# A change to a kernel

A Trainium2 kernel in raw Bass for eight cores. Each change is traced through the code before it is run; then its result is given, and at the end why.

## The inputs

From the reference program:

~~~python
kernel_name = 'mk_prb_d1_jaxref_1024_65b510'
def setup_inputs(seed: int = 0):
    np.random.seed(seed)
    _w = jnp.asarray
    def _L0_attn_setup():
        import jax, jax.numpy as jnp
        import numpy as np
        B, L, H, I, K, G = (2, 4096, 1024, 2048, 4, 8)
        EPS = 1e-05
        def _layernorm(x, g, b):
            m = x.mean(-1, keepdims=True)
            v = jnp.var(x, axis=-1, keepdims=True)
            return (x - m) * jax.lax.rsqrt(v + EPS) * g + b
        key = jax.random.key(seed)
        ks = jax.random.split(key, 8)
        s = 0.02
        return {'hidden_states': jax.random.normal(ks[0], (B, L, H), jnp.float32), 'in_proj_w': jax.random.normal(ks[1], (2 * I, H), jnp.float32) * s, 'conv_w': jax.random.normal(ks[2], (I, I // G, K), jnp.float32) * s, 'conv_b': jax.random.normal(ks[3], (I,), jnp.float32) * s, 'ln_g': jnp.ones((I,), jnp.float32), 'ln_b': jnp.zeros((I,), jnp.float32), 'fc_w': jax.random.normal(ks[4], (H, I), jnp.float32) * s, 'fc_b': jnp.zeros((H,), jnp.float32), 'cproj_w': jax.random.normal(ks[5], (I, H), jnp.float32) * s, 'cproj_b': jnp.zeros((I,), jnp.float32), 'out_w': jax.random.normal(ks[6], (H, I), jnp.float32) * s}
    _L0_attn_in = _L0_attn_setup()
    def _L0_ffn_setup():
        import jax, jax.numpy as jnp
        import numpy as np
        D_IN, D_HID = (1024, 4096)
        def _ternary(key, shape):
            return jax.random.randint(key, shape, -1, 2).astype(jnp.float32)
        def _tlin(x, w, s):
            return jnp.einsum('bsi,oi->bso', x, w) * s
        key = jax.random.key(seed)
        ks = jax.random.split(key, 12)
        inv = lambda fan: 1.0 / np.sqrt(fan).astype(np.float32)
        return {'x': jax.random.normal(ks[0], (4, 2048, D_IN), dtype=jnp.float32), 'w1_w': _ternary(ks[1], (D_HID, D_IN)), 'w1_s': jax.random.uniform(ks[2], (D_HID,), dtype=jnp.float32) * inv(D_IN), 'w2_w': _ternary(ks[3], (D_HID, D_IN)), 'w2_s': jax.random.uniform(ks[4], (D_HID,), dtype=jnp.float32) * inv(D_IN), 'h1_w': _ternary(ks[5], (D_HID, D_HID)), 'h1_s': jax.random.uniform(ks[6], (D_HID,), dtype=jnp.float32) * inv(D_HID), 'h2_w': _ternary(ks[7], (D_HID, D_HID)), 'h2_s': jax.random.uniform(ks[8], (D_HID,), dtype=jnp.float32) * inv(D_HID), 'w3_w': _ternary(ks[9], (D_IN, D_HID)), 'w3_s': jax.random.uniform(ks[10], (D_IN,), dtype=jnp.float32) * inv(D_HID)}
    _L0_ffn_in = _L0_ffn_setup()
    _d = {
        "L0_attn_hidden_states": _L0_attn_in["hidden_states"],
        "L0_attn_in_proj_w": _L0_attn_in["in_proj_w"],
        "L0_attn_conv_w": _L0_attn_in["conv_w"],
        "L0_attn_conv_b": _L0_attn_in["conv_b"],
        "L0_attn_ln_g": _L0_attn_in["ln_g"],
        "L0_attn_ln_b": _L0_attn_in["ln_b"],
        "L0_attn_fc_w": _L0_attn_in["fc_w"],
        "L0_attn_fc_b": _L0_attn_in["fc_b"],
        "L0_attn_cproj_w": _L0_attn_in["cproj_w"],
        "L0_attn_cproj_b": _L0_attn_in["cproj_b"],
        "L0_attn_out_w": _L0_attn_in["out_w"],
        "L0_ffn_w1_w": _L0_ffn_in["w1_w"],
        "L0_ffn_w1_s": _L0_ffn_in["w1_s"],
        "L0_ffn_w2_w": _L0_ffn_in["w2_w"],
        "L0_ffn_w2_s": _L0_ffn_in["w2_s"],
        "L0_ffn_h1_w": _L0_ffn_in["h1_w"],
        "L0_ffn_h1_s": _L0_ffn_in["h1_s"],
        "L0_ffn_h2_w": _L0_ffn_in["h2_w"],
        "L0_ffn_h2_s": _L0_ffn_in["h2_s"],
        "L0_ffn_w3_w": _L0_ffn_in["w3_w"],
        "L0_ffn_w3_s": _L0_ffn_in["w3_s"],
    }
    _x0 = _d["L0_attn_hidden_states"]
    _d["L0_attn_hidden_states"] = jax.random.normal(jax.random.fold_in(jax.random.key(seed), 1), (2, 8192, 1024), dtype=_x0.dtype)
    del _x0
    return _d
~~~

## The kernel

This version passes the check below. Parts that the changes do not touch are left out, as marked.

~~~python
import contextlib
import numpy as np
import concourse.bass as bass
import concourse.mybir as mybir
from concourse.bass_utils import run_bass_kernel_spmd
F32 = mybir.dt.float32
BF16 = mybir.dt.bfloat16
AF = mybir.ActivationFunctionType
ALU = mybir.AluOpType
B = 2
SEQ = 8192
H = 1024
I = 2048
FH = 4096
KTAP = 4
NCORE = 8
HC = H // 128
IC = I // 128
FC = FH // 128
# ... lines 20 to 31 left out
def vec128(v):
    return np.ascontiguousarray(np.asarray(v).reshape(-1, 128).T)
P_CONVB, P_LNG, P_LNB, P_FCB, P_CPB = 0, 16, 32, 48, 56
P_W1S, P_W2S, P_H1S, P_H2S = 72, 104, 136, 168
HALO = 128
T = 1024
NT = 512
NP = 2
TOK = NP * T
SLOT = 8192
WSLOT = 2048
A0, A1, A2, B0, B1, B2, T1, T2, T3, T4 = [j * SLOT for j in range(10)]
RING = 10 * SLOT
BF_END = RING + 8 * WSLOT
WX, WY, WZ, WV, WW = (0, 6), (1, 4), (2, 5), 3, 7
W3_RING = (1, 2, 0, 3, 7, 4, 5, 6)
# ... lines 48 to 64 stand in the diff
    base = 224 * p + 1
    if which == "P1":
        return base if j == 0 else base + 7 * (j - 1) + 5
    order = QUAD_ORDER_16 if j == 16 else QUAD_ORDER
    step = order.index(which) + 1
    if j == 31 and step > 5:
        step -= 1
    return base + 7 * j + step
def prod_bank(q):
    return (0, 4, 5, 6)[(q - 1) % 4]
W3_BANK = (1, 2, 3, 7, 0, 4, 5, 6)
def panel_bank(m, col):
    if m == 31:
        return (1, 2, 3, 7)[col]
    return 4 * (0 if m == 0 else (m - 1) % 2) + col
def build_program():
    nc = bass.Bass("TRN2", target_bir_lowering=False)
    def din(name, shape):
        return nc.dram_tensor(name, shape, F32, kind="ExternalInput").ap()
# ... lines 84 to 94 left out
    params_d = din("params", [128, 200])
# ... lines 96 to 98 left out
    out_d = nc.dram_tensor("out", [TOK, H], F32, kind="ExternalOutput").ap()
    scr_d = nc.dram_tensor("scr", [TOK, H], F32, kind="Internal").ap()
    c12_d = nc.dram_tensor("c12", [2 * NP, 128, 16, NT], BF16, kind="Internal").ap()
    w3b_d = nc.dram_tensor("w3b", [FC, 128, H], BF16, kind="Internal").ap()
    es = contextlib.ExitStack()
    ab = es.enter_context(nc.sbuf_tensor("ab", [128, BF_END], BF16))
    af = es.enter_context(nc.sbuf_tensor("af", [128, 6 * 512], F32))
    stg = es.enter_context(nc.sbuf_tensor("stg", [128, 2 * 512], BF16))
    params = es.enter_context(nc.sbuf_tensor("params_s", [128, 200], F32))
    consts = es.enter_context(nc.sbuf_tensor("consts_s", [128, 8], F32))
# ... lines 109 to 114 stand in the diff
    bn6 = es.enter_context(nc.sbuf_tensor("bn6", [128, 12], F32))
    nc.const_aps.register(F32, EPS, consts[:, 0:1])
    nc.const_aps.register(F32, 0.0, consts[:, 1:2])
    nc.const_aps.register(F32, 1.0, consts[:, 2:3])
    bk = [es.enter_context(nc.psum_tensor(f"bk{j}", [128, 512], F32)) for j in range(8)]
    def el(base, n):
        return ab[:, base:base + n]
    def el32(base, n):
# ... lines 123 to 130 stand in the diff
        return el(T3 + k * T + t * NT, NT)
    def hn(k, t):
        return el(B0 + k * T + t * NT, NT)
    def u_t(k, t):
        return el(A2 + k * T + t * NT, NT)
    def hh(m, t):
        base = (A0, T2)[t] if m < 16 else (A1, A2)[t]
        return el(base + (m % 16) * NT, NT)
    def act_out(layer, quarter, m):
        return el(((B0, B1, B2) if layer == 0 else (A0, A1, A2))[quarter] + m * NT, NT)
    def act_in(layer, quarter, k):
        return el(((A0, A1, A2) if layer == 0 else (B0, B1, B2))[quarter] + k * NT, NT)
    def act_in_range(layer, quarter, c0, c1):
        return el(((A0, A1, A2) if layer == 0 else (B0, B1, B2))[quarter] + c0 * NT, (c1 - c0) * NT)
    def tq(base, c0, c1):
        return el(base + c0 * NT, (c1 - c0) * NT)
    def wslot(s):
        return el(RING + s * WSLOT, WSLOT)
# ... lines 149 to 154 left out
    def row(r):
        return af[:, r * 512:(r + 1) * 512]
# ... lines 157 to 168 left out
    def part(q, t, low):
        return el(T1 + 4096 + (4 * q + 2 * t + low) * 512, 512)
    def xstage(p, i):
        return el32(B0 + i * 2048, 1024) if p == 0 and i < 8 else el32(T1 + (i % 2) * 2048, 1024)
    def xnt(idx):
        return el(T1 + 4096 + (idx % 4) * 1024, 1024)
    def sem(name):
        return es.enter_context(nc.semaphore(name))
    def sems(name, n):
        return [sem(f"{name}{j}") for j in range(n)]
    d_ones, d_ident, d_params, d_consts = sem("d_ones"), sem("d_ident"), sem("d_params"), sem("d_consts")
    d_x = sems("d_x", 9)
    d_w = sems("d_w", 8)
    d_w3b = sems("d_w3b", 8)
    d_w3c = sem("d_w3c")
    d_ow = sems("d_ow", 8)
    d_xr, d_scr = sems("d_xr", 3), sems("d_scr", 3)
# ... lines 186 to 191 stand in the diff
    t_w1, t_w2, a_sil, v_hh = sem("t_w1"), sem("t_w2"), sem("a_sil"), sem("v_hh")
    t_fc, a_u, t_cp, v_rc = sem("t_fc"), sem("a_u"), sem("t_cp"), sem("v_rc")
    t_out, v_att = sem("t_out"), sem("v_att")
    t_p = sem("t_p")
    v_s1, v_s2, v_s3, v_s4 = sem("v_s1"), sem("v_s2"), sem("v_s3"), sem("v_s4")
    v_t1, v_t2, v_t3, v_t4 = sem("v_t1"), sem("v_t2"), sem("v_t3"), sem("v_t4")
    v_u2, v_u4, v_c11, v_c22 = sem("v_u2"), sem("v_u4"), sem("v_c11"), sem("v_c22")
    v_c21, v_c12 = sem("v_c21"), sem("v_c12")
    a_p1, a_c11, a_c22, a_c21, a_c12 = sem("a_p1"), sem("a_c11"), sem("a_c22"), sem("a_c21"), sem("a_c12")
    t_w3k, t_w3, v_w3 = sem("t_w3k"), sem("t_w3"), sem("v_w3")
# ... lines 202 to 212 left out
    def ring_count(p, i):
        return 16 * (p * loads_per_pass(i % 8) + i // 8 + 1)
# ... lines 215 to 221 left out
    block = es.enter_context(nc.Block())
    @block.gpsimd
    def _(gpsimd):
        def load(i, p, src):
            gpsimd.dma_start(out=wslot(i % 8), in_=src).then_inc(d_w[i % 8], 16)
        def load2(i, p, src):
            gpsimd.dma_start(out=wslot(i % 8).rearrange("p (c f) -> p c f", c=2),
                             in_=src.rearrange("c p f -> p c f")).then_inc(d_w[i % 8], 16)
        gpsimd.dma_start(out=identb[:, :], in_=identf_d).then_inc(d_ident, 16)
        for p in range(NP):
# ... lines 232 to 240 stand in the diff
                s, kind = divmod(i, 3)
                if i >= 8:
                    a1_done(i - 8)
                elif p > 0:
                    gpsimd.wait_ge(t_w3k, 16 * (2 * p - 1) + 2 * W3_RING.index(i) + 2)
                if p == 0 and i == 1:
                    gpsimd.wait_ge(d_x[3], 16)
                if kind == 0:
                    load2(i, p, inproj_d[2 * s:2 * s + 2])
                elif kind == 1:
# ... lines 251 to 257 left out
                    a1_done(16 + m)
                else:
                    gpsimd.wait_ge(t_w2, 64 * p + 2 * (m - 8) + 2)
                load(R_W12A + m, p, w12_d[m])
            for m in range(HC):
                gpsimd.wait_ge(t_w2, 64 * p + 2 * (m + NA - 8) + 2)
# ... lines 264 to 270 stand in the diff
                                 in_=outw_d[2 * i:2 * i + 2].rearrange("c p f -> p c f")).then_inc(d_ow[i], 16)
            for i in range(8):
                gpsimd.wait_ge(t_fc, 16 * p + 8 + i + 1)
                load2(R_CP + i, p, cproj_d[2 * i:2 * i + 2])
            for m in range(NA, FC):
                if m < NA + 8:
# ... lines 277 to 280 left out
            def load_h(s, j, half, low):
                hd = h1_d if j < 16 else h2_d
                mm = j % 16 + (16 if low else 0)
                gpsimd.dma_start(out=wpan(s, 16), in_=hd[mm, :, half * 16:half * 16 + 16, :]).then_inc(d_w[s], 16)
# ... lines 285 to 340 left out
    def _(sync):
# ... lines 342 to 345 left out
        def rows_of(p, o):
            tc, half = divmod(o, 2)
# ... lines 348 to 353 left out
        for p in range(NP):
            def load_xr(o):
                rr, cc = rows_of(p, o)
                sync.dma_start(out=row(o % 3), in_=x_d[HALO + rr.start:HALO + rr.stop, cc]).then_inc(d_xr[o % 3], 16)
            if p > 0:
                sync.wait_ge(v_w3, 16 * p)
            for o in range(3):
                load_xr(o)
            for o in range(16):
                rr, cc = rows_of(p, o)
                sync.wait_ge(v_att, 16 * p + o + 1)
                sync.dma_start(out=scr_d[rr, cc], in_=row(3 + o % 3)).then_inc(d_scr[o % 3], 16)
                if o + 3 < 16:
                    load_xr(o + 3)
            for layer in range(2):
                ly = 2 * p + layer
                for m in range(15):
                    st = ly * 15 + m
                    sync.wait_ge(a_c12, 16 * ly + m + 1)
                    sync.dma_start(out=c12_d[ly, :, m, :], in_=stg[:, (st % 2) * 512:(st % 2) * 512 + 512]).then_inc(
# ... lines 374 to 383 left out
            sync.dma_start(out=el32(T3, 1024), in_=w3sb_d).then_inc(d_w3s, 16)
            def load_acc(o):
                rr, cc = rows_of(p, o)
                sync.dma_start(out=row(o % 3), in_=scr_d[rr, cc]).then_inc(d_acc[o % 3], 16)
# ... lines 388 to 399 left out
            for o in range(16):
                rr, cc = rows_of(p, o)
                sync.wait_ge(v_w3, 16 * p + o + 1)
                sync.dma_start(out=out_d[rr, cc], in_=row(3 + o % 3)).then_inc(d_out[o % 3], 16)
# ... lines 404 to 408 left out
        for r in range(3):
            sync.wait_ge(d_out[r], 16 * NP * (6 if r == 0 else 5))
    @block.tensor
    def _(tensor):
        def xpose(p, i):
            idx = 9 * p + i
            bank = 4 + i % 4 if p == 0 else W3_BANK[i % 4]
# ... lines 416 to 421 left out
            elif i < 4:
                tensor.wait_ge(v_w3, 16 * (p - 1) + i + 1)
            else:
                tensor.wait_ge(a_xn, 9 + i - 3)
            dst = bk[bank][:, :].bitcast(BF16)
            for k in range(HC):
# ... lines 428 to 447 stand in the diff
                tensor.wait_ge(a_xn, 9 * p + 4 * (t + 1))
            tile_bank_free(p, n)
            pan = wslot(li % 8).rearrange("p (c k m) -> p c k m", c=2, k=HC)
            for k in range(HC):
                ins = tensor.matmul(bk[n % 3][:, :], pan[:, ch, k, :], xn(k, t), start=(k == 0), stop=(k == HC - 1))
            ins.then_inc(t_a, 1)
        def halo(s):
            li = 3 * s
            if s == 0:
                tensor.wait_ge(a_xn, 9)
            else:
                tensor.wait_ge(a_halo, s)
            pan = wslot(li % 8).rearrange("p (c k m) -> p c k m", c=2, k=HC)
            for ch in range(2):
                for k in range(HC):
# ... lines 463 to 483 stand in the diff
            else:
                tensor.wait_ge(v_w3, 16 * p)
            for r in range(4):
                q, t = divmod(r, 2)
                tensor.wait_ge(v_split, 4 * p + r + 1)
                for low in range(2):
                    ins = tensor.matmul(bk[4 + r][:, :], onesb[:, :], part(q, t, low), start=(low == 0), stop=(low == 1))
                ins.then_inc(t_st, 1)
        def panel(p, m):
            li = ring_of_panel(m)
            tensor.wait_ge(d_w[li % 8], ring_count(p, li))
            pan = wslot(li % 8).rearrange("p (c k m) -> p c k m", c=2, k=HC)
            for col in range(4):
                w, t = divmod(col, 2)
                bank = panel_bank(m, col)
                if m == 1 and col == 2:
# ... lines 500 to 508 stand in the diff
                    tensor.wait_ge(v_att, 16 * p + (8 if m == NA else 12) + col + 1)
                elif m == 31:
                    tensor.wait_ge(v_hh, 64 * p + (60, 59, 60, 62)[col])
                elif m == 1:
                    tensor.wait_ge(v_hh, 64 * p + t + 1)
                else:
                    tensor.wait_ge(v_hh, 64 * p + 2 * (m - 2) + t + 1)
                for k in range(HC):
                    ins = tensor.matmul(bk[bank][:, :], pan[:, w, k, :], xn(k, t), start=(k == 0), stop=(k == HC - 1))
                ins.then_inc(t_w1 if w == 0 else t_w2, 1)
        def fc(p, f):
            t, m = divmod(f, 8)
            li = R_FC + m
            bank = (4 + f) % 8
            if t == 0:
                tensor.wait_ge(d_w[li % 8], ring_count(p, li))
# ... lines 525 to 532 left out
            for k in range(IC):
                ins = tensor.matmul(bk[bank][:, :], wpan(li % 8, IC)[:, k, :], hn(k, t), start=(k == 0), stop=(k == IC - 1))
            ins.then_inc(t_fc, 1)
        def cproj(p, c):
            m, t = divmod(c, 2)
            li = R_CP + m // 2
            bank = (4 + c) % 8
            if c % 4 == 0:
                tensor.wait_ge(d_w[li % 8], ring_count(p, li))
# ... lines 542 to 547 left out
            pan = wslot(li % 8).rearrange("p (c k m) -> p c k m", c=2, k=HC)
            for k in range(HC):
                ins = tensor.matmul(bk[bank][:, :], pan[:, m % 2, k, :], u_t(k, t), start=(k == 0), stop=(k == HC - 1))
            ins.then_inc(t_cp, 1)
        def out_proj(p):
            for o in range(16):
                tc, half = divmod(o, 2)
# ... lines 555 to 560 left out
                for kc in range(IC):
# ... lines 562 to 564 left out
                    ins = tensor.matmul(bk[(4 + o) % 8][:, :],
                                        hn(kc, tc // 4)[:, (tc % 4) * 128:(tc % 4) * 128 + 128],
                                        outw(kc // 2)[:, c0:c0 + 512], start=(kc == 0), stop=(kc == IC - 1))
                ins.then_inc(t_out, 1)
        def product(p, j, which, s, src, ready=None):
            q = prod(p, j, which)
            bank = prod_bank(q)
            for k in range(16):
# ... lines 573 to 576 left out
                ins = tensor.matmul(bk[bank][:, :], wpan(s, 16)[:, k, :], src(k), start=(k == 0), stop=(k == 15))
            ins.then_inc(t_p, 1)
# ... lines 579 to 592 left out
        def p6(p, j):
            g = 32 * p + j
            first = j % 16 == 0
# ... lines 596 to 604 left out
        def p5(p, j):
            g = 32 * p + j
            first = j % 16 == 0
# ... lines 608 to 622 left out
        def quad(p, j):
            g = 32 * p + j
            layer = j // 16
            first = j % 16 == 0
# ... lines 627 to 652 left out
        def w3_mm(t, b, kc):
            tcl, half = divmod(b, 2)
            if kc < 16:
                src = el((A0, T2)[t] + kc * NT + tcl * 128, 128)
            else:
                src = el((A1, A2)[t] + (kc - 16) * NT + tcl * 128, 128)
            c0 = (kc % 2) * H + half * 512
            return tensor.matmul(bk[W3_BANK[b]][:, :], src, w3pair(kc // 2)[:, c0:c0 + 512], start=(kc == 0), stop=(kc == FC - 1))
        def w3(p):
            for t in range(2):
                for kc in range(16):
                    if t == 0 and kc % 2 == 0:
                        s = W3_RING[kc // 2]
                        tensor.wait_ge(d_w[s], w3_count(p, s))
# ... lines 667 to 670 left out
                    for b in range(8):
# ... lines 672 to 676 left out
                        if kc == 0 and t == 1:
                            tensor.wait_ge(v_w3, 16 * p + b + 1)
# ... lines 679 to 683 left out
                        ins = w3_mm(t, b, kc)
                    ins.then_inc(t_w3k, 1)
                for b in range(8):
                    for kc in range(16, FC):
# ... lines 688 to 692 left out
                        ins = w3_mm(t, b, kc)
                    ins.then_inc(t_w3, 1)
                    if t == 0 and p + 1 < NP and b >= 2:
                        xpose(p + 1, b - 2)
                if t == 0 and p + 1 < NP:
# ... lines 698 to 701 left out
        for p in range(NP):
            for s in range(9):
                if s < 8:
                    for i in range(8):
                        if p == 0 and s == 0 and i in (1, 2, 3):
                            xpose(0, 2 + 2 * i)
                            if i < 3:
                                xpose(0, 3 + 2 * i)
                        if p == 0 and s == 0 and i == 4:
                            pass
                        in_proj(p, s, i)
# ... lines 713 to 720 stand in the diff
                fc(p, f)
            for c in range(32):
                cproj(p, c)
            out_proj(p)
            for m in range(NA, 31):
                panel(p, m)
# ... lines 727 to 732 left out
    def _(scalar):
        def rstd(p, i):
# ... lines 735 to 737 left out
            scalar.activation(statr[:, i:i + 1], statmv[:, 2 * i + 1:2 * i + 2], AF.Ln, bias=EPS, scale=1.0)
            scalar.drain()
            scalar.activation(statr[:, i:i + 1], statr[:, i:i + 1], AF.Exp, bias=0.0, scale=-0.5).then_inc(a_rstd, 1)
        def xn_out(p, i):
            bank = 4 + i % 4 if p == 0 else W3_BANK[i % 4]
            scalar.wait_ge(t_xp, 9 * p + i + 1)
            src = bk[bank][:, :].bitcast(BF16).rearrange("p (k n) -> p k n", k=HC)
            if i < 8:
                dst = el(B2, 8 * T).rearrange("p (k n) -> p k n", k=HC)[:, :, i * 128:(i + 1) * 128]
                scalar.activation(dst, src, AF.Copy, bias=0.0, scale=1.0).then_inc(a_xn, 1)
            else:
                dst = xnh[:, :].rearrange("p (k n) -> p k n", k=HC)
                scalar.activation(dst, src[:, :, 124:128], AF.Copy, bias=0.0, scale=1.0).then_inc(a_xn, 1)
# ... lines 751 to 764 stand in the diff
            else:
                if s >= 2:
                    scalar.wait_ge(v_conv, 32 * p + 4 * (s - 1))
# ... lines 768 to 781 stand in the diff
                scalar.wait_ge(v_conv, 32 * p + 4 * g + c + 1)
                if g >= 1:
                    scalar.wait_ge(v_acc, 32 * p + 4 * (g - 1) + c + 1)
                scalar.activation(sqr(c), hg(2 * g + ch, t), AF.Square, bias=0.0, scale=1.0).then_inc(a_sq, 1)
        def ln_rstd(p):
            for t in range(2):
                scalar.wait_ge(v_var, 2 * p + t + 1)
                scalar.activation(ln_r(t), ln_r(t), AF.Ln, bias=EPS, scale=1.0)
            scalar.drain()
            for t in range(2):
                scalar.activation(ln_r(t), ln_r(t), AF.Exp, bias=0.0, scale=-0.5).then_inc(a_r, 1)
        def ln_affine(p, i):
            t, k = divmod(i, 16)
            scalar.wait_ge(v_cent, 32 * p + i + 1)
            scalar.activation(hn(k, t), ln_tmp(i), AF.Identity, bias=params[:, P_LNB + k:P_LNB + k + 1],
                              scale=params[:, P_LNG + k:P_LNG + k + 1]).then_inc(a_hn, 1)
        def panel_silu(p, m):
            for t in range(2):
# ... lines 800 to 803 left out
                scalar.activation(stg[:, t * 512:t * 512 + 512], bk[panel_bank(m, t)][:, :], AF.Silu, bias=0.0,
                                  scale=params[:, P_W1S + m:P_W1S + m + 1]).then_inc(a_sil, 1)
        def snapshot(p, j):
            scalar.wait_ge(t_p, prod(p, j, "P1"))
            scalar.activation(row(j % 2), bk[prod_bank(prod(p, j, "P1"))][:, :], AF.Copy, bias=0.0,
                              scale=1.0).then_inc(a_p1, 1)
        def gelu(dst, src, layer, mm, inc):
            base = P_H1S if layer == 0 else P_H2S
            scalar.activation(dst, src, AF.Gelu, bias=0.0, scale=params[:, base + mm:base + mm + 1]).then_inc(inc, 1)
        def quad_out(p, j):
# ... lines 814 to 824 left out
            if m < 15:
                st = (2 * p + layer) * 15 + m
                if st >= 2:
                    scalar.wait_ge(d_c12[st % 2], 16 * (st // 2))
                gelu(stg[:, (st % 2) * 512:(st % 2) * 512 + 512], row(3), layer, m, a_c12)
            else:
                gelu(tq(T2, 15, 16), row(3), layer, m, a_c12)
        scalar.wait_ge(d_consts, 16)
        scalar.activation(statr[:, 8:9], consts[:, 2:3], AF.Ln, bias=EPS, scale=1.0)
# ... lines 834 to 837 left out
            xn_out(0, i)
            if i == 7:
                scalar.wait_ge(d_params, 16)
        for p in range(NP):
            for s in range(9):
                if s < 8:
                    for i in range(8):
# ... lines 845 to 850 stand in the diff
            i = 0
            for m in range(1, NA):
                panel_silu(p, m)
                for _ in range(LN_PER_PANEL[m]):
                    ln_affine(p, i)
                    i += 1
            for f in range(16):
                t, m = divmod(f, 8)
                scalar.wait_ge(t_fc, 16 * p + f + 1)
                scalar.activation(u_t(m, t), bk[(4 + f) % 8][:, :], AF.Silu, bias=params[:, P_FCB + m:P_FCB + m + 1],
                                  scale=1.0).then_inc(a_u, 1)
# ... lines 862 to 875 left out
    def _(vector):
        inv_n = 1.0 / float(I)
        def xstats(p, i):
            xt = xstage(p, i)
            vector.wait_ge(d_x[i if p == 0 else i % 2], 16 if p == 0 else 16 * (i // 2 + 2))
            vector.drain()
            vector.bn_stats(bn6[:, 0:6], xt[:, 0:512])
            vector.bn_stats(bn6[:, 6:12], xt[:, 512:1024])
            vector.drain()
            vector.bn_aggr(statmv[:, 2 * i:2 * i + 2], bn6[:, :]).then_inc(v_stats, 1)
        def xnorm(p, i):
            idx = 9 * p + i
            vector.wait_ge(a_rstd, idx + 1)
            if idx >= 4:
# ... lines 890 to 903 stand in the diff
                return
            other = hg(0, t) if g == 0 else acc(0, t)
            vector.drain()
            vector.tensor_tensor(acc(0, t), other, hg(2 * g + ch, t), ALU.add)
        def sum_sq(p, g, c):
            ch, t = divmod(c, 2)
            vector.wait_ge(a_sq, 32 * p + 4 * g + c + 1)
            vector.drain()
            if g == 0 and ch == 0:
                vector.tensor_copy(acc(1, t), sqr(c)).then_inc(v_acc, 1)
            else:
                vector.tensor_tensor(acc(1, t), acc(1, t), sqr(c), ALU.add).then_inc(v_acc, 1)
        def split(q, t):
            vector.drain()
            vector.tensor_copy(part(q, t, 0), acc(q, t))
            vector.drain()
            vector.tensor_tensor(part(q, t, 1), acc(q, t), part(q, t, 0), ALU.subtract).then_inc(v_split, 1)
        def ln_rows(p):
# ... lines 922 to 924 left out
            vector.drain()
            for t in range(2):
                vector.tensor_tensor(ln_tmp(t), ln_mean(t), ln_mean(t), ALU.mult)
            vector.drain()
            for t in range(2):
                vector.scalar_tensor_tensor(ln_r(t), bk[6 + t][:, :], inv_n, ln_tmp(t), ALU.mult,
                                            ALU.subtract).then_inc(v_var, 1)
        def ln_center(p, i):
# ... lines 933 to 938 left out
            vector.drain()
            vector.tensor_tensor(tmp, hg(k, t), ln_mean(t), ALU.subtract)
            vector.drain()
            vector.tensor_tensor(tmp, tmp, ln_r(t), ALU.mult).then_inc(v_cent, 1)
        def panel_out(p, m):
            for t in range(2):
# ... lines 945 to 947 left out
                vector.scalar_tensor_tensor(hh(m, t), bk[panel_bank(m, 2 + t)][:, :],
                                            params[:, P_W2S + m:P_W2S + m + 1], stg[:, t * 512:t * 512 + 512],
                                            ALU.mult, ALU.mult).then_inc(v_hh, 1)
        def tsum1(layer, b):
            c0, c1 = TB[b]
            vector.tensor_tensor(tq(T1, c0, c1), tq(T2, c0, c1), act_in_range(layer, 0, c0, c1),
                                 ALU.subtract).then_inc(v_t1, 1)
        def tsum3(layer, b):
            c0, c1 = TB[b]
            vector.tensor_tensor(tq(T3, c0, c1), act_in_range(layer, 2, c0, c1), tq(T2, c0, c1),
                                 ALU.subtract).then_inc(v_t3, 1)
        def tsum2(layer, b):
            c0, c1 = TB[b]
            vector.tensor_tensor(tq(T2, c0, c1), act_in_range(layer, 2, c0, c1), tq(T1, c0, c1),
                                 ALU.subtract).then_inc(v_t2, 1)
        def tsum4(layer, b):
            c0, c1 = TB[b]
            vector.tensor_tensor(tq(T4, c0, c1), act_in_range(layer, 1, c0, c1), tq(T2, c0, c1),
                                 ALU.subtract).then_inc(v_t4, 1)
        def s1_s3(p, j):
            x, y, z = WX[j % 2], WY[j % 2], WZ[j % 2]
            vector.wait_ge(d_w[y], h_count(p, y, j))
            vector.wait_ge(d_w[z], h_count(p, z, j))
# ... lines 971 to 974 left out
            vector.tensor_tensor(wslot(WV), wslot(y), wslot(z), ALU.add).then_inc(v_s1, 1)
            vector.wait_ge(d_w[x], h_count(p, x, j))
            vector.drain()
            vector.tensor_tensor(wslot(y), wslot(x), wslot(y), ALU.subtract).then_inc(v_s3, 1)
        def s2(p, j):
            x = WX[j % 2]
            vector.wait_ge(t_p, prod(p, j, "P1"))
            vector.drain()
            vector.tensor_tensor(wslot(x), wslot(WV), wslot(x), ALU.subtract).then_inc(v_s2, 1)
        def s4(p, j):
            x = WX[j % 2]
            vector.wait_ge(d_w[WW], h_count(p, WW, j))
            vector.wait_ge(t_p, prod(p, j, "P6"))
            vector.drain()
            vector.tensor_tensor(wslot(x), wslot(WW), wslot(x), ALU.subtract).then_inc(v_s4, 1)
        def bank_of(p, j, which):
            return bk[prod_bank(prod(p, j, which))][:, :]
        def u2(p, j):
# ... lines 993 to 997 left out
            vector.drain()
            vector.tensor_tensor(row(2), bank_of(p, j, "P6"), row(j % 2), ALU.add).then_inc(v_u2, 1)
        def u4(p, j):
# ... lines 1001 to 1007 left out
            vector.drain()
            vector.tensor_tensor(row(3), bank_of(p, j, "P5"), row(2), ALU.add).then_inc(v_u4, 1)
        def c11(p, j):
# ... lines 1011 to 1013 left out
            vector.tensor_tensor(c11_row(j), bank_of(p, j, "P2"), row(j % 2), ALU.add).then_inc(v_c11, 1)
        def u3_c22(p, j):
# ... lines 1016 to 1019 left out
            vector.drain()
            vector.tensor_tensor(row(4), bank_of(p, j, "P7"), row(3), ALU.add)
            vector.tensor_tensor(row(2), bank_of(p, j, "P7"), row(2), ALU.add).then_inc(v_c22, 1)
        def c21(p, j):
            vector.wait_ge(t_p, prod(p, j, "P4"))
            vector.drain()
            vector.tensor_tensor(row(2), bank_of(p, j, "P4"), row(2), ALU.add).then_inc(v_c21, 1)
        def c12(p, j):
            vector.wait_ge(t_p, prod(p, j, "P3"))
            vector.drain()
            vector.tensor_tensor(row(3), bank_of(p, j, "P3"), row(3), ALU.add).then_inc(v_c12, 1)
        def w3_out(p, o):
            t, b = divmod(o, 8)
            half = b % 2
# ... lines 1034 to 1038 left out
            if o >= 3 or p > 0:
                vector.wait_ge(d_out[o % 3], 16 * (p * (6 if o % 3 == 0 else 5) + o // 3))
            dst = row(3 + o % 3)
            vector.tensor_tensor(dst, bk[W3_BANK[b]][:, :], el32(T3 + half * 1024, 512), ALU.mult)
            vector.wait_ge(d_acc[o % 3], 16 * (p * (6 if o % 3 == 0 else 5) + o // 3 + 1))
            vector.drain()
            vector.tensor_tensor(dst, dst, row(o % 3), ALU.add).then_inc(v_w3, 1)
        xstats(0, 0)
        for i in range(9):
            if i < 8:
                xstats(0, i + 1)
# ... lines 1050 to 1061 stand in the diff
                sum_sq(p, 7, c)
            for t in range(2):
                split(1, t)
            panel_out(p, 0)
            ln_rows(p)
            i = 0
# ... lines 1068 to 1072 left out
            for c in range(32):
                m, t = divmod(c, 2)
                vector.wait_ge(t_cp, 32 * p + c + 1)
                vector.scalar_tensor_tensor(hn(m, t), bk[(4 + c) % 8][:, :], params[:, P_CPB + m:P_CPB + m + 1],
                                            hg(m, t), ALU.add, ALU.add).then_inc(v_rc, 1)
            for o in range(16):
# ... lines 1079 to 1082 left out
                elif p > 0:
                    vector.wait_ge(d_out[o], 16 * p * (6 if o == 0 else 5))
                vector.tensor_tensor(row(3 + o % 3), bk[(4 + o) % 8][:, :], row(o % 3), ALU.add).then_inc(v_att, 1)
            for m in range(NA, 32):
# ... lines 1087 to 1089 left out
                if m in (19, 23, 27, 30, 31):
                    b = (19, 23, 27, 30, 31).index(m)
                    vector.drain()
                    tsum1(0, b)
                    tsum3(0, b)
                    vector.drain()
                    tsum2(0, b)
                    vector.drain()
# ... lines 1098 to 1100 left out
            for j in range(32):
# ... lines 1102 to 1114 left out
                if j == 15:
# ... lines 1116 to 1133 left out
                    vector.drain()
                    for b in range(1, 5):
                        tsum2(1, b)
                    vector.drain()
# ... lines 1138 to 1156 left out
def kernel(L0_attn_hidden_states, L0_attn_in_proj_w, L0_attn_conv_w,
# ... lines 1158 to 1164 left out
    shared = {
# ... lines 1166 to 1170 left out
        "w12T": np.ascontiguousarray(np.stack(
            [lhsT_panels(f32(L0_ffn_w1_w)), lhsT_panels(f32(L0_ffn_w2_w))],
            axis=2)).reshape(FC, 128, 2 * HC * 128),
# ... lines 1174 to 1178 left out
        "onesf": np.ones((128, 128), np.float32),
        "identf": np.eye(128, dtype=np.float32),
        "consts": np.ascontiguousarray(np.broadcast_to(
            np.array([EPS, 0.0, 1.0, -1.0, 0.0, 0.0, 0.0, 0.0], np.float32),
            (128, 8))),
    }
    params = np.zeros((128, 200), np.float32)
    params[:, 0:16] = vec128(f32(L0_attn_conv_b))
    params[:, 16:32] = vec128(f32(L0_attn_ln_g))
    params[:, 32:48] = vec128(f32(L0_attn_ln_b))
    params[:, 48:56] = vec128(f32(L0_attn_fc_b))
    params[:, 56:72] = vec128(f32(L0_attn_cproj_b))
    params[:, 72:104] = vec128(f32(L0_ffn_w1_s))
    params[:, 104:136] = vec128(f32(L0_ffn_w2_s))
    params[:, 136:168] = vec128(f32(L0_ffn_h1_s))
# ... lines 1194 to 1199 stand in the diff
        s = chunk * TOK
        if chunk == 0:
# ... lines 1202 to 1208 stand in the diff
    nc = build_program()
    res = run_bass_kernel_spmd(nc, in_maps, core_ids=list(range(NCORE)))
# ... lines 1211 to 1215 stand in the diff
~~~

## The check

Each version is built for the chip and then run in the instruction-level simulator with its race detector on. The run must end, and the outputs must be finite and agree with the reference within bounds. A version can fail by a data race, a semaphore race, a deadlock, NaN or inf, wrong values, a read of memory that it has not written, or a refusal by the build. The simulator fills memory that was never written with NaN and refuses most reads of bytes that still belong to an earlier tile. The race detector takes semaphore waits and drains, with what follows from them, as order. Queue order serves between TensorE's matmuls and transposes, except in the row-tile case below; on another engine it does not order a compute instruction's write after an earlier compute instruction's read, whatever the distance. It also counts as data races, when nothing orders them, two engines on one PSUM bank and 32-partition quadrant, reads included; two matmuls from different row tiles of one tiling mode into one bank and quadrant; and two Pool instructions in which different Q7 cores both read or both write the same 16 partitions, the cores being counted from each operand's start partition. A wait on an engine's compute instruction covers its earlier compute instructions. Most reads of SBUF or PSUM bytes last written under another tensor's name are refused, padding included.

## Change 1, to the kernel above

~~~diff
--- before.py
+++ after.py
@@ -48,17 +48,6 @@
 TB = ((0, 4), (4, 8), (8, 12), (12, 15), (15, 16))
 NA = 12
 LN_PER_PANEL = (0,) + (3,) * 10 + (2,)
-def group_tile(s, i):
-    return i if s == 0 else 8 + 12 * (s - 1) + i
-def conv_tile(g, c):
-    return 8 + 12 * g + 8 + c if g < 7 else 92 + c
-def tile_at(n):
-    if n < 8:
-        return "g", 0, n
-    if n >= 92:
-        return "c", 7, n - 92
-    s, i = divmod(n - 8, 12)
-    return ("g", s + 1, i) if i < 8 else ("c", s, i - 8)
 QUAD_ORDER = ("P6", "P5", "P2", "P7", "P1 of the next", "P4", "P3")
 QUAD_ORDER_16 = ("P2", "P5", "P6", "P7", "P1 of the next", "P4", "P3")
 def prod(p, j, which):
@@ -109,6 +98,7 @@
     onesb = es.enter_context(nc.sbuf_tensor("onesb", [128, 128], BF16))
     identb = es.enter_context(nc.sbuf_tensor("identb", [128, 128], BF16))
     xnh = es.enter_context(nc.sbuf_tensor("xnh", [128, HC * 4], BF16))
+    plast = es.enter_context(nc.sbuf_tensor("plast", [128, IC], F32))
     hsave = es.enter_context(nc.sbuf_tensor("hsave", [128, IC * 4], BF16))
     statmv = es.enter_context(nc.sbuf_tensor("statmv", [128, 2 * 9], F32))
     statr = es.enter_context(nc.sbuf_tensor("statr", [128, 9], F32))
@@ -123,8 +113,13 @@
         return ab[:, base:base + 2 * n].bitcast(F32)
     def xn(k, t):
         return el(B2 + k * T + t * NT, NT)
+    PART = 2 + NT
     def hring(ch):
-        return A1 + (ch % 4) * 1028
+        return A1 + (ch % 4) * 3 * PART
+    def csum(g):
+        return el(A2 + 4096 + (g % 2) * 1024, 1024)
+    def odd_row(oc):
+        return el32((A2 + 6144, A1 + 12 * PART)[oc % 2], PART)
     def sil(ch, t):
         return el(A2 + (ch % 4) * T + t * NT, NT)
     def hg(k, t):
@@ -186,6 +181,7 @@
     d_acc, d_out = sems("d_acc", 3), sems("d_out", 3)
     d_c12, d_rl, d_w3s = sems("d_c12_", 2), sems("d_rl", 4), sem("d_w3s")
     v_stats, a_rstd, v_norm, t_xp, a_xn = sem("v_stats"), sem("a_rstd"), sem("v_norm"), sem("t_xp"), sem("a_xn")
+    t_cv, v_hsum, v_csum, a_odd, v_c0, v_c2 = sem("t_cv"), sem("v_hsum"), sem("v_csum"), sem("a_odd"), sem("v_c0"), sem("v_c2")
     t_a, t_halo, a_a, a_halo, v_conv = sem("t_a"), sem("t_halo"), sem("a_a"), sem("a_halo"), sem("v_conv")
     a_sq, t_st, v_acc, v_split = sem("a_sq"), sem("t_st"), sem("v_acc"), sem("v_split")
     v_var, a_r, v_cent, a_hn = sem("v_var"), sem("a_r"), sem("v_cent"), sem("a_hn")
@@ -232,9 +228,9 @@
             def a1_done(i):
                 s, kind = divmod(i, 3)
                 if kind == 2:
-                    gpsimd.wait_ge(t_a, 96 * p + conv_tile(s, 3) + 1)
+                    gpsimd.wait_ge(t_cv, 48 * p + 6 * s + 6)
                 else:
-                    gpsimd.wait_ge(t_a, 96 * p + group_tile(s, 7) + 1)
+                    gpsimd.wait_ge(t_a, 64 * p + 8 * s + 8)
                     if kind == 0 and p == 0:
                         gpsimd.wait_ge(t_halo, s + 1)
             for i in range(24):
@@ -264,7 +260,7 @@
                 load(R_FC + m, p, fc_d[m])
             for i in range(8):
                 if i == 0:
-                    gpsimd.wait_ge(t_a, 96 * (p + 1))
+                    gpsimd.wait_ge(t_cv, 48 * (p + 1))
                 elif i == 4:
                     gpsimd.wait_ge(a_hn, 32 * (p + 1))
                 gpsimd.dma_start(out=outw(i).rearrange("p (c f) -> p c f", c=2),
@@ -428,20 +424,15 @@
                 ins = tensor.transpose(dst[:, k * 128:(k + 1) * 128], xnt(idx)[:, k * 128:(k + 1) * 128], identb[:, :])
             ins.then_inc(t_xp, 1)
         def tile_bank_free(p, n):
-            if n < 3:
-                if p > 0:
-                    tensor.wait_ge(v_w3, 16 * (p - 1) + 8 + W3_BANK.index(n) + 1)
-                return
-            kind, s, i = tile_at(n - 3)
-            if kind == "g":
-                tensor.wait_ge(a_a, 64 * p + 8 * s + i + 1)
-            else:
-                tensor.wait_ge(v_conv, 32 * p + 4 * s + i + 1)
+            if n >= 3:
+                tensor.wait_ge(a_a, 64 * p + n - 3 + 1)
+            elif p > 0:
+                tensor.wait_ge(v_w3, 16 * (p - 1) + 8 + W3_BANK.index(n) + 1)
         def in_proj(p, s, i):
             t, kind = divmod(i, 4)
             ch = kind % 2
             li = 3 * s + kind // 2
-            n = group_tile(s, i)
+            n = 8 * s + i
             if t == 0 and ch == 0:
                 tensor.wait_ge(d_w[li % 8], ring_count(p, li))
             if s == 0 and kind == 0:
@@ -463,21 +454,37 @@
                     ins = tensor.matmul(bk[3][:, ch * 4:ch * 4 + 4], pan[:, ch, k, :], xnh[:, k * 4:k * 4 + 4],
                                         start=(k == 0), stop=(k == HC - 1))
             ins.then_inc(t_halo, 1)
-        def conv(p, g, c):
-            ch, t = divmod(c, 2)
+        def conv(p, g, ch):
+            oc = 2 * g + ch
             li = 3 * g + 2
-            n = conv_tile(g, c)
-            if c == 0:
+            if ch == 0:
                 tensor.wait_ge(d_w[li % 8], ring_count(p, li))
                 tensor.wait_ge(a_halo, 8 * p + g + 1)
-            tile_bank_free(p, n)
+                tensor.wait_ge(v_hsum, 16 * p + 2 * g + 2)
+                tensor.wait_ge(v_csum, 8 * p + g + 1)
             pan = wslot(li % 8).rearrange("p (c i k m) -> p c i k m", c=2, i=2, k=KTAP)
-            for q in range(2 * KTAP):
-                icl, k = divmod(q, KTAP)
-                base = hring(2 * g + icl) + t * NT + 1 + k
-                ins = tensor.matmul(bk[n % 3][:, :], pan[:, ch, icl, k, :], el(base, NT),
-                                    start=(q == 0), stop=(q == 2 * KTAP - 1))
-            ins.then_inc(t_a, 1)
+            both = csum(g).rearrange("p (c i j m) -> p c i j m", c=2, i=2, j=2)
+            def taps(out, weights, part, first, n):
+                for q in range(4):
+                    icl, j = divmod(q, 2)
+                    base = hring(2 * g + icl) + part * PART + first + j
+                    ins = tensor.matmul(out, weights(icl, j), el(base, n), start=(q == 0), stop=(q == 3))
+                return ins
+            def bank(r):
+                return bk[4 + (3 * oc + r) % 4][:, :]
+            if p == 0:
+                taps(bk[3][:, 16 + oc:17 + oc], lambda icl, j: pan[:, ch, icl, 2 * j, :], 1, 0, 1)
+            if oc >= 2:
+                tensor.wait_ge(v_c2, 16 * p + oc - 1)
+            elif p > 0:
+                tensor.wait_ge(v_w3, 16 * p)
+            taps(bank(0), lambda icl, j: pan[:, ch, icl, 2 * j, :], 1, 1, NT).then_inc(t_cv, 1)
+            if oc >= 1:
+                tensor.wait_ge(a_odd, 16 * p + oc)
+            taps(bank(1), lambda icl, j: pan[:, ch, icl, 2 * j + 1, :], 0, 1, NT).then_inc(t_cv, 1)
+            if oc >= 1:
+                tensor.wait_ge(v_c0, 16 * p + oc)
+            taps(bank(2), lambda icl, j: both[:, ch, icl, j, :], 2, 1, NT).then_inc(t_cv, 1)
         def stats(p):
             if p == 0:
                 tensor.wait_ge(d_ones, 16)
@@ -500,9 +507,9 @@
                     stats(p)
                 if m == 0:
                     if col < 3:
-                        tensor.wait_ge(v_conv, 32 * p + 29 + col + 1)
-                    elif p == 0:
-                        tensor.wait_ge(a_halo, 8)
+                        tensor.wait_ge(a_a, 64 * p + 61 + (2 + col) % 3 + 1)
+                    else:
+                        tensor.wait_ge(a_odd, 16 * (p + 1))
                 elif m == 2:
                     tensor.wait_ge(v_var, 2 * (p + 1))
                 elif m in (NA, NA + 1):
@@ -713,8 +720,8 @@
                     if p == 0:
                         halo(s)
                 if s >= 1:
-                    for c in range(4):
-                        conv(p, s - 1, c)
+                    for ch in range(2):
+                        conv(p, s - 1, ch)
             for m in range(NA):
                 panel(p, m)
             for f in range(16):
@@ -751,14 +758,14 @@
         def in_proj_out(p, s, i):
             t, kind = divmod(i, 4)
             ch = 2 * s + kind % 2
-            n = group_tile(s, i)
+            n = 8 * s + i
             ps = bk[n % 3]
-            scalar.wait_ge(t_a, 96 * p + n + 1)
+            scalar.wait_ge(t_a, 64 * p + n + 1)
             if kind < 2:
-                dst = el(hring(ch) + 4 + t * NT, NT)
-                if p == 0 and t == 1:
+                dst = el(hring(ch) + t * PART + 2, NT)
+                if p == 0:
                     scalar.activation(dst, ps[:, :], AF.Copy, bias=0.0, scale=1.0)
-                    scalar.activation(hsave[:, ch * 4:ch * 4 + 4], ps[:, 508:512], AF.Copy, bias=0.0,
+                    scalar.activation(hsave[:, ch * 4 + 2 * t:ch * 4 + 2 * t + 2], ps[:, 510:512], AF.Copy, bias=0.0,
                                       scale=1.0).then_inc(a_a, 1)
                 else:
                     scalar.activation(dst, ps[:, :], AF.Copy, bias=0.0, scale=1.0).then_inc(a_a, 1)
@@ -768,14 +775,24 @@
                 scalar.activation(sil(ch, t), ps[:, :], AF.Silu, bias=0.0, scale=1.0).then_inc(a_a, 1)
         def halo_out(p, s):
             ch = 2 * s
-            dst = el(hring(ch), 2 * 1028).rearrange("p (c n) -> p c n", c=2)[:, :, 0:4]
+            dst = el(hring(ch), 6 * PART).rearrange("p (c b n) -> p c b n", c=2, b=3)[:, :, 0:2, 0:2]
             if p == 0:
                 scalar.wait_ge(t_halo, s + 1)
-                src = bk[3][:, 0:8]
-            else:
-                src = hsave[:, ch * 4:ch * 4 + 8]
-            scalar.activation(dst, src.rearrange("p (c n) -> p c n", c=2), AF.Copy, bias=0.0,
-                              scale=1.0).then_inc(a_halo, 1)
+                src = bk[3][:, 0:8].rearrange("p (c i e) -> p c e i", c=2, i=2)
+            else:
+                src = hsave[:, ch * 4:ch * 4 + 8].rearrange("p (c e i) -> p c e i", c=2, e=2)
+            scalar.activation(dst, src, AF.Copy, bias=0.0, scale=1.0).then_inc(a_halo, 1)
+        def odd_out(p, oc):
+            ps = bk[4 + (3 * oc) % 4]
+            scalar.wait_ge(t_cv, 48 * p + 3 * oc + 1)
+            if oc >= 2:
+                scalar.wait_ge(v_c0, 16 * p + oc - 1)
+            if p == 0:
+                scalar.activation(plast[:, oc:oc + 1], ps[:, 511:512], AF.Copy, bias=0.0, scale=1.0)
+                scalar.activation(odd_row(oc)[:, 0:1], bk[3][:, 16 + oc:17 + oc], AF.Copy, bias=0.0, scale=1.0)
+            else:
+                scalar.activation(odd_row(oc)[:, 0:1], plast[:, oc:oc + 1], AF.Copy, bias=0.0, scale=1.0)
+            scalar.activation(odd_row(oc)[:, 1:1 + NT], ps[:, :], AF.Copy, bias=0.0, scale=1.0).then_inc(a_odd, 1)
         def squares(p, g):
             for c in range(4):
                 ch, t = divmod(c, 2)
@@ -845,6 +862,8 @@
                         in_proj_out(p, s, i)
                     halo_out(p, s)
                 if s >= 1:
+                    odd_out(p, 2 * s - 2)
+                    odd_out(p, 2 * s - 1)
                     squares(p, s - 1)
             panel_silu(p, 0)
             ln_rstd(p)
@@ -890,14 +909,40 @@
                 vector.wait_ge(t_xp, idx - 3)
             vector.tensor_scalar(xnt(idx), xstage(p, i), statmv[:, 2 * i:2 * i + 1], statr[:, i:i + 1],
                                  ALU.subtract, ALU.mult).then_inc(v_norm, 1)
-        def conv_out(p, g, c):
-            ch, t = divmod(c, 2)
+        def even_odd_sums(p, g):
+            for ch in range(2):
+                ic = 2 * g + ch
+                vector.wait_ge(a_a, 64 * p + 8 * g + 4 + ch + 1)
+                if ch == 0:
+                    vector.wait_ge(a_halo, 8 * p + g + 1)
+                vector.tensor_tensor(el(hring(ic) + 2 * PART + 1, NT + 1), el(hring(ic) + 1, NT + 1),
+                                     el(hring(ic) + PART + 1, NT + 1), ALU.add).then_inc(v_hsum, 1)
+        def tap_sums(p, g):
+            li = 3 * g + 2
+            vector.wait_ge(d_w[li % 8], ring_count(p, li))
+            pan = wslot(li % 8).rearrange("p (q e m) -> p q e m", q=8, e=2)
+            vector.tensor_tensor(csum(g).rearrange("p (q m) -> p q m", q=8), pan[:, :, 0, :], pan[:, :, 1, :],
+                                 ALU.add).then_inc(v_csum, 1)
+        def conv_out(p, g, ch):
             oc = 2 * g + ch
-            n = conv_tile(g, c)
-            vector.wait_ge(t_a, 96 * p + n + 1)
-            vector.wait_ge(a_a, 64 * p + 8 * g + 4 * t + 2 + ch + 1)
-            vector.scalar_tensor_tensor(hg(oc, t), bk[n % 3][:, :], params[:, P_CONVB + oc:P_CONVB + oc + 1],
-                                        sil(oc, t), ALU.add, ALU.mult).then_inc(v_conv, 1)
+            prev, odd = odd_row(oc)[:, 0:NT], odd_row(oc)[:, 1:1 + NT]
+            bias = params[:, P_CONVB + oc:P_CONVB + oc + 1]
+            vector.wait_ge(t_cv, 48 * p + 3 * oc + 2)
+            vector.wait_ge(a_odd, 16 * p + oc + 1)
+            vector.wait_ge(a_a, 64 * p + 8 * g + 4 + 2 + ch + 1)
+            if oc == 0 and p > 0:
+                for r in range(3):
+                    vector.wait_ge(d_out[r], 16 * p * (6 if r == 0 else 5))
+            even = bk[4 + (3 * oc + 1) % 4][:, :]
+            vector.drain()
+            vector.tensor_tensor(row(3), even, prev, ALU.add)
+            vector.tensor_tensor(row(4), even, odd, ALU.add).then_inc(v_c0, 1)
+            vector.drain()
+            vector.scalar_tensor_tensor(hg(oc, 0), row(3), bias, sil(oc, 0), ALU.add, ALU.mult).then_inc(v_conv, 1)
+            vector.wait_ge(t_cv, 48 * p + 3 * oc + 3)
+            vector.tensor_tensor(row(5), bk[4 + (3 * oc + 2) % 4][:, :], row(4), ALU.subtract).then_inc(v_c2, 1)
+            vector.drain()
+            vector.scalar_tensor_tensor(hg(oc, 1), row(5), bias, sil(oc, 1), ALU.add, ALU.mult).then_inc(v_conv, 1)
         def sum_h(g, c):
             ch, t = divmod(c, 2)
             if g == 0 and ch == 0:
@@ -1050,12 +1095,18 @@
             xnorm(0, i)
         vector.wait_ge(d_params, 16)
         for p in range(NP):
-            for g in range(8):
-                for c in range(4):
-                    if g >= 1:
-                        sum_sq(p, g - 1, c)
-                    conv_out(p, g, c)
-                    sum_h(g, c)
+            for st in range(9):
+                if st < 8:
+                    even_odd_sums(p, st)
+                    tap_sums(p, st)
+                if st >= 1:
+                    g = st - 1
+                    for ch in range(2):
+                        conv_out(p, g, ch)
+                        for t in range(2):
+                            if g >= 1:
+                                sum_sq(p, g - 1, 2 * ch + t)
+                            sum_h(g, 2 * ch + t)
             for t in range(2):
                 split(0, t)
             for c in range(4):
@@ -1194,6 +1245,8 @@
     params[:, 168:200] = vec128(f32(L0_ffn_h2_s))
     shared["params"] = params
     cores_per_b = NCORE // B
+    half = np.concatenate([np.arange(0, T, 2), np.arange(1, T, 2)])
+    order = np.concatenate([p * T + half for p in range(NP)])
     in_maps = []
     for c in range(NCORE):
         b, chunk = divmod(c, cores_per_b)
@@ -1202,7 +1255,7 @@
             halo = np.zeros((128, H), np.float32)
         else:
             halo = x[b, s - 128:s]
-        xc = np.ascontiguousarray(np.concatenate([halo, x[b, s:s + TOK]], axis=0))
+        xc = np.ascontiguousarray(np.concatenate([halo, x[b, s:s + TOK][order]], axis=0))
         m = dict(shared)
         m["x"] = xc
         in_maps.append(m)
@@ -1211,5 +1264,5 @@
     out = np.empty((B, SEQ, H), np.float32)
     for c in range(NCORE):
         b, chunk = divmod(c, cores_per_b)
-        out[b, chunk * TOK:(chunk + 1) * TOK] = res.results[c]["out"]
+        out[b, chunk * TOK + order] = res.results[c]["out"]
     return out
~~~

### Trace

1. Hunks in order.
 - Lines 48: `group_tile`, `conv_tile`, `tile_at` removed.
 - 109: new SBUF tensor `plast` [128,16] F32.
 - 123: `hring` becomes three parts of 514 per channel in A1; `csum` and `odd_row` placed in A2 and A1.
 - 186: six new semaphores.
 - 232, 264: Pool's ring and `outw` waits now use `t_cv` and `t_a` of 64 per pass.
 - 428: in_proj tiles rotate alone over banks 0 to 2.
 - 463: `conv` uses banks 4 to 7 and, at p == 0, column 16+oc of bank 3.
 - 500: `panel(p, 0)` waits on `a_a` and `a_odd`.
 - 713: two `conv` calls per group.
 - 751, 768, 845: `in_proj_out`, `halo_out`, new `odd_out`.
 - 890, 1050: new vector sums, a new `conv_out` through rows 3 to 5, and a new loop.
 - 1194 to 1211: tokens permuted, evens first, in each 1024 block.

2. Space, in bytes per partition: ab 196608, af 12288, stg 2048, params 800, consts 32, onesb 256, identb 256, xnh 64, plast 64, hsave 128, statmv 72, statr 36, bn6 48. The total is 212700 against about 208 KiB. It fits, even with small padding.

3. Do the new SBUF areas overlap? `hring` reaches A1+3*1542+1542 = A1+6168. `odd_row(1)` spans A1+6168 to A1+7196. `sil` fills A2+0 to 4096, `csum` A2+4096 to 6144, `odd_row(0)` A2+6144 to 7172. All lie inside 8192 and are disjoint.

4. Could `outw` loads (place left out) overwrite `odd_row(1)` while vector reads it for oc 15? `t_cv` 48 alone does not cover that read. But the Pool loop before it waits `t_w2, 64 * p + 2 * (m + NA - 8) + 2`, 24 at m = 7, which is panel 11; that panel waited on `v_hh`, which vector issues after every `conv_out`. Ordered.

5. Banks 0 to 2: tile n waits `a_a` n-3+1, the reader of the same bank. For panel 0, col 0 waits 64 (n=63, bank 0), col 1 waits 62 (n=61, bank 1), col 2 waits 63 (n=62, bank 2). These match.

6. Banks 4 to 7, `4 + (3 * oc + r) % 4`. At oc=0 they are 4,5,6; oc=1: 7,4,5; oc=2: 6,7,4. Bank 4 at oc=1 r=1 waits `a_odd` 1, the only reader of oc 0's r=0. Bank 5 at oc=1 r=2 waits `v_c0` 1. Bank 6 at oc=2 r=0 waits `v_c2` 1. A middle trip, oc=7: bank 5 first, last used as oc 5's r=2, waits `v_c2` 6. Each reuse follows its reader. At the start of pass 0 the transposes in 4 to 7 have been read, since `halo(0)` waits `a_xn` 9.

7. Bank 3 at p == 0 has three users now: `halo(s)` writes columns 0:8, `halo_out` reads them on ScalarE, and `taps(bk[3][:, 16 + oc:17 + oc], ...)` writes one column that `odd_out` reads on ScalarE. Are the new writes held off the ScalarE reads?
 The tensor order at s=1 is in_proj(1, 0..7), `halo(1)`, then `conv(0, 0, 0)`. Before the bank 3 taps, conv waits `d_w`, `a_halo` >= 1, `v_hsum` >= 2 and `v_csum` >= 1.
 `a_halo` 1 is `halo_out(0, 0)`. The ScalarE instruction that now reads bank 3 is `halo_out(0, 1)`, which waits `t_halo` 2, the end of `halo(1)`, and increments `a_halo` to 2.
 So after `halo(1)` TensorE goes on to the taps, while ScalarE is released by the same `halo(1)` to read `bk[3][:, 0:8]`. `v_hsum` 2 and `v_csum` 1 come from vector at st=0, which waited only `a_a` 6 and `a_halo` 1. None of these follows `halo_out(0, 1)`. In the other direction, `halo_out(0, 1)` needs only `t_halo` 2, which does not cover the taps issued later.

8. Do disjoint columns excuse it? The Trainium skill's PSUM page says a collision goes by bank and quadrant, not address: a TensorE write beside a ScalarE read at disjoint columns of one bank still collides. Both use all 128 partitions, so all four quadrants. The check counts the same.

9. A second place on the same bank: at oc=1 the taps write `bk[3][:, 17:18]` before `tensor.wait_ge(a_odd, 16 * p + oc)`; the only wait in front is none at all for oc=1 in p=0 (`ch` is 1, and `v_c2` starts at oc 2, after the bank 3 taps). Meanwhile `odd_out(0, 0)`, released by `t_cv` 1, reads `bk[3][:, 16:17]`. Tensor waited only `v_c0` for nothing at oc=0, so this read is unordered with the oc=1 write too.
 At oc=2 the taps precede the `v_c2` wait also; the preceding tensor waits reach `a_odd` 1 only, so `odd_out(0, 1)`, which reads column 17, is not covered by those; group 1's `v_hsum` does not follow it either.

10. Hring write after read: ScalarE writes group s parts after `t_a` of in_proj(s), issued after conv(s-2), which waited `v_hsum` for s-2; a wait on a TensorE instruction covers its earlier ones. Vector's third part at st=g follows `conv_out(g-2)`, which waited `t_cv` for all three products. No hazard here.

11. Vector rows: `conv_out` drains before rows 3 and 4, before reading row 3, and before reading row 5; row 4's read follows a drain after its write. Each reuse in the next call follows a drain. Pass 1 first waits `d_out` 96, 80, 80 for rows 3 to 5, which matches six and five stores. `tensor_tensor` takes one PSUM input each. Legal.

12. Cycles: conv(g) needs vector st=g sums, which come before `conv_out(g)`; `odd_out(oc)` needs `v_c0` oc-1, from an earlier channel; `squares(g)` follows both `odd_out` calls of the group. Each wait looks back. No deadlock appears.

13. Values: an odd output is H(odd) taps as split: bank 0 weights 0 and 2 on odd parts, bank 1 weights 1 and 3 on even parts, bank 2 summed weights on summed parts. For an even token, `even + prev` gives taps 1,3 on evens and 0,2 on odds shifted by one. For an odd token, bank 2 minus both leaves taps 0,2 on evens and 1,3 on odds. Correct, with `plast` carrying the shift into pass 1.

14. Weighing: arithmetic, space and the other banks hold. Bank 3 carries a TensorE write and a ScalarE read with no order between them, at s=1 of pass 0, and this missing order exists on every schedule. The forecast is a data race reported on PSUM bank 3, first between conv's one-column taps and `halo_out(0, 1)` or `odd_out(0, 0)`.

Verdict before the run: it fails with a data race (chance of passing: 4 in 100).

### Result

The version failed with a data race.

~~~text
PsumBankConflict: PSUM bank conflict (core 0): Activation READ(bk3) and the earlier PE WRITE(bk3) both use PSUM bank 3, partitions 0-31, and nothing orders them: the earlier instruction is PE instruction #252 and engine Activation is only synchronized with PE instructions through #232.
Prior Instruction I-1679 :  PE Matmult out=[dt.float32@bk3_set+17:[[512, 128], [1, 1]]] in=[dt.bfloat16@ab_set+10249:[[98304, 128], [1, 1]], dt.bfloat16@ab_set+87808:[[98304, 128], [1, 128]]] start_tensor_calc=False stop_tensor_calc=True tile_size=(128, 128) tile_position=(0, 0) 
Current Instruction I-16877 : ACT Activation out=[dt.bfloat16@ab_set+11276:[[98304, 128], [1542, 2], [514, 2], [1, 2]]] in=[dt.float32@bk3_set:[[512, 128], [4, 2], [1, 2], [2, 2]], 0, 1, 0] func=ActivationFunctionType.Copy  update:S[a_halo]++1
~~~

## Trying a fix

Step 7 found this: the Activation READ is `halo_out(0, 1)`, writing from ab+11276, `hring(2)`. PE #252 writes bk3+17, the oc 1 taps, beyond #232. Step 9 names the sibling, `odd_out`. Every bank 3 tap must wait for both readers; `a_halo` and `a_odd` supply that.

~~~diff
--- before.py
+++ after.py
@@ -474,4 +474,8 @@
                 return bk[4 + (3 * oc + r) % 4][:, :]
             if p == 0:
+                if ch == 0 and g < 7:
+                    tensor.wait_ge(a_halo, g + 2)
+                if oc >= 1:
+                    tensor.wait_ge(a_odd, oc)
                 taps(bk[3][:, 16 + oc:17 + oc], lambda icl, j: pan[:, ch, icl, 2 * j, :], 1, 0, 1)
             if oc >= 2:
~~~

`a_halo` g+2 puts the taps after `halo_out(0, g + 1)`, and `a_odd` oc after the previous column's read. The next `halo` follows both `odd_out` calls through the `a_a` waits of its `in_proj` tiles. Deadlock is the new risk, but `halo_out(0, g + 1)` needs only `v_conv` 4g, from conv(g-1), and its halo matmuls are already issued. A race in left-out aliases or bf16 rounding of the summed taps could still show; both seem less likely than a pass. Chance of passing: 86 in 100.

The patched version passed the check.

The pass confirms in the simulator that both waits order the bank 3 accesses without deadlock; the patched version was not run on a chip. It cures the race and gives up pass 0 overlap: the taps of odd `oc` and of `oc` 14 now trail `odd_out`, and even-`oc` taps before group 7 trail the next group's `halo_out`. For even `oc` before group 7 the new `a_odd` wait is redundant.

"Every bank 3 tap" is false: `oc` 0 has no earlier `odd_out`. "needs only `v_conv` 4g" is false: up to that call ScalarE also waits on `t_a`, `t_halo`, `v_acc`, `t_cv` and `v_c0`.

## Why change 1 failed

The deciding rule, from the Trainium skill's PSUM page and the check alike, is that two engines conflict by bank and quadrant, so disjoint columns do not help. On a chip the page measures a TensorE write beside a ScalarE read raising `PSUM_COLLISION` and returning wrong data.

Before the change TensorE wrote bank 3 in the group loop only in `halo`, which from s=1 on waits `a_halo, s`. The new taps follow `halo(1)` with no wait for `halo_out(0, 1)`, which that same `halo(1)` releases.

The trace in hindsight. Step 7 decided it, with step 8 supplying the bank rule.

Step 7 is false in "waited only `a_a` 6 and `a_halo` 1": vector also waited `a_a` 5, and `d_w` in `tap_sums`.

Step 9 is false at oc=2 in saying that `odd_out(0, 1)` is not covered: `in_proj(0, 2, 7)` has n=23 and waits `a_a` 21, a group 2 increment that ScalarE issues after `odd_out(0, 1)`.

Its "waited only `v_c0`" at oc=0 is false too, since that wait stands under `if oc >= 1`. Its oc=1 claim against `odd_out(0, 0)` holds in the code, but the message pairs the oc=1 taps with the read of step 7, `halo_out(0, 1)`. One run tested both new waits together, so it does not prove the `a_odd` one by itself.

The pass of the patched version supports step 13 in the simulator. Step 4 rests partly on left-out placement.

To carry over. When new matmuls use a spare column of a PSUM bank that another engine already reads, check that they are ordered against every access by that engine to the same bank and quadrants, including reads of other columns released by an earlier semaphore count.
